# A change to a kernel

A Trainium2 kernel in Tile. Each change is traced through the code before it is run; then its result is given, and at the end why.

## The inputs

From the reference program:

~~~python
kernel_name = 'mk_macaron_d1_jaxref_r8_0da64a'
_drawn_inputs = setup_inputs
def setup_inputs(seed: int=0):
    np.random.seed(seed)
    _w = jnp.asarray
    def _L0_attn_setup():
        import jax, jax.numpy as jnp
        import numpy as np
        BATCH, SEQ, D_EMBED, N_HEADS, D_HEAD = (1, 256, 128, 16, 64)
        MASK_VAL = 10000000000.0
        key = jax.random.key(seed)
        ks = jax.random.split(key, 5)
        s = 1.0 / np.sqrt(D_EMBED).astype(np.float32)
        return {'x': jax.random.normal(ks[0], (BATCH, SEQ, D_EMBED), jnp.float32), 'W_Q': jax.random.normal(ks[1], (N_HEADS, D_HEAD, D_EMBED), jnp.float32) * s, 'W_K': jax.random.normal(ks[2], (N_HEADS, D_HEAD, D_EMBED), jnp.float32) * s, 'W_V': jax.random.normal(ks[3], (N_HEADS, D_HEAD, D_EMBED), jnp.float32) * s, 'W_O': jax.random.normal(ks[4], (N_HEADS, D_EMBED, D_HEAD), jnp.float32) * s}
    _L0_attn_in = _L0_attn_setup()
    def _L0_ffn_setup():
        import jax, jax.numpy as jnp
        import numpy as np
        NEG_INF = jnp.float32(-1000000000.0)
        def _router(x, Wr, br, top_k=2):
            logits = jnp.einsum('bsd,de->bse', x, Wr) + br
            _, top_idx = jax.lax.top_k(logits, top_k)
            num_experts = logits.shape[-1]
            mask = jnp.any(top_idx[..., None] == jnp.arange(num_experts), axis=-2)
            sparse_logits = jnp.where(mask, logits, NEG_INF)
            weights = jax.nn.softmax(sparse_logits, axis=-1)
            return (weights, top_idx, mask)
        key = jax.random.key(seed)
        ks = jax.random.split(key, 8)
        B, S, D, E, H = (4, 256, 128, 8, 512)
        sd = 1.0 / np.sqrt(D)
        sh = 1.0 / np.sqrt(H)
        x = jax.random.normal(ks[0], (B, S, D), dtype=jnp.float32)
        Wr = jax.random.normal(ks[1], (D, E), dtype=jnp.float32) * sd
        br = jnp.zeros((E,), dtype=jnp.float32)
        W1 = jax.random.normal(ks[2], (E, D, H), dtype=jnp.float32) * sd
        b1 = jnp.zeros((E, H), dtype=jnp.float32)
        W2 = jax.random.normal(ks[3], (E, H, D), dtype=jnp.float32) * sh
        b2 = jnp.zeros((E, D), dtype=jnp.float32)
        return {'x': x, 'Wr': Wr, 'br': br, 'W1': W1, 'b1': b1, 'W2': W2, 'b2': b2}
    _L0_ffn_in = _L0_ffn_setup()
    _d = {'L0_attn_x': _L0_attn_in['x'], 'L0_attn_W_Q': _L0_attn_in['W_Q'], 'L0_attn_W_K': _L0_attn_in['W_K'], 'L0_attn_W_V': _L0_attn_in['W_V'], 'L0_attn_W_O': _L0_attn_in['W_O'], 'L0_ffn_Wr': _L0_ffn_in['Wr'], 'L0_ffn_br': _L0_ffn_in['br'], 'L0_ffn_W1': _L0_ffn_in['W1'], 'L0_ffn_b1': _L0_ffn_in['b1'], 'L0_ffn_W2': _L0_ffn_in['W2'], 'L0_ffn_b2': _L0_ffn_in['b2']}
    _x0 = _d['L0_attn_x']
    _d['L0_attn_x'] = jax.random.normal(jax.random.fold_in(jax.random.key(seed), 1), (8, 512, 128), dtype=_x0.dtype)
    del _x0
    return _d
def setup_inputs(seed=0):
    import zlib
    import numpy as np
    out = dict(_drawn_inputs(seed))
    spreads = {'L0_ffn_br': (0.0, 0.1), 'L0_ffn_b1': (0.0, 0.1), 'L0_ffn_b2': (0.0, 0.1)}
    factors = {}
    for name, (base, spread) in spreads.items():
        noise = np.random.default_rng([zlib.crc32(name.encode()), seed]).standard_normal(out[name].shape)
        drawn = base * np.exp(spread * noise) if base else spread * noise
        out[name] = jnp.asarray(drawn.astype(out[name].dtype))
    for name, factor in factors.items():
        out[name] = (out[name] * factor).astype(out[name].dtype)
    return out
~~~

## The kernel

This version passes the check below. Parts that the changes do not touch are left out, as marked.

~~~python
from contextlib import ExitStack, contextmanager, nullcontext
import concourse.bass as bass
import concourse.tile as tile
from concourse import bass_isa, mybir
from concourse._compat import with_exitstack
F32 = mybir.dt.float32
F16 = mybir.dt.float16
BF = mybir.dt.bfloat16
I32 = mybir.dt.int32
AF = mybir.ActivationFunctionType
ALU = mybir.AluOpType
AX = mybir.AxisListType
PSUM = bass.MemoryType.PSUM
DRAM = bass.MemoryType.DRAM
NB, SEQ, D = 8, 512, 128
NH, DH = 16, 64
NE, HID = 8, 512
TS = SEQ // 128
WCOLS = 4 * HID
# ... lines 20 to 23 left out
FIRST, LAST = 0, NB - 1
# ... lines 25 to 28 left out
def drain(steps):
    for _ in steps:
        pass
class Kernel:
    def __init__(self, ctx, tc, a):
        self.ctx, self.tc, self.nc, self.a = ctx, tc, tc.nc, a
        self.groups = 0
# ... lines 36 to 47 stand in the diff
        nc.gpsimd.memset(maskf, 0.0)
        nc.gpsimd.affine_select(
            out=maskf, in_=maskf, pattern=[[-1, 128]], compare_op=ALU.is_ge,
            fill=-(2.0 ** 100), base=0, channel_multiplier=1,
        )
        self.mask = c.tile([128, 512], BF, name="mask")
# ... lines 54 to 61 left out
        self.lowb = c.tile([128, 128], BF, name="lowb")
        nc.vector.tensor_copy(self.lowb, low)
        self.onesb = c.tile([128, 128], BF, name="onesb")
        nc.vector.memset(self.onesb, 1.0)
        self.center = c.tile([128, 128], F32, name="center")
# ... lines 67 to 71 left out
        self.onesp = c.tile([1, 128], F32, name="onesp")
# ... lines 73 to 86 left out
        self.jf = c.tile([24, 64], F32, name="jf")
        nc.vector.tensor_copy(self.jf, ji)
        pi = c.tile([24, 1], I32, name="pi")
        nc.gpsimd.iota(pi, pattern=[[0, 1]], base=0, channel_multiplier=1)
        self.later = c.tile([24, 2], F32, name="later")
        for k in range(2):
            nc.vector.tensor_scalar(
                self.later[:, k : k + 1], pi, float(NE * (k + 1)), -1.0, ALU.is_ge, ALU.mult
            )
# ... lines 96 to 101 stand in the diff
        nc.vector.tensor_scalar(
            self.pick, self.jf[:, 0:NE], self.pf, 1.0 / D, ALU.is_equal, ALU.mult
        )
    def warm_up(self):
        ps = self.mtile([128, 2 * D], "ps_0")
        for _ in range(20):
            self.nc.tensor.matmul(ps, lhsT=self.zero[:, 0:D], rhs=self.zero, start=True, stop=True)
    def pools(self):
        self.small = self.pool("small", 4)
        self.mid = self.pool("mid", 2)
        self.xp = self.pool("x", 5)
        self.rowp = self.pool("rows", 7)
        self.pm = self.pool("pm", 2, space=PSUM)
        self.psS = self.pool("psS", 2, space=PSUM)
        self.psH = self.pool("psH", 1, space=PSUM)
        self.psZ = self.pool("psZ", 2, space=PSUM)
        self.pyf = self.pool("pyf", 1, space=PSUM)
        self.routep = self.pool("routep", 1)
        self.top = self.pool("top", 1)
        self.bx = self.pool("bx", 2)
# ... lines 122 to 128 stand in the diff
        self.A = self.c.tile([128, 2, NH, D], F16, name="A")
        self.wv = self.c.tile([128, 2, NH * DH], F16, name="wvs")
        self.wo = self.c.tile([128, 2, 8, D], F16, name="wos")
        self.room = {
            k: self.dram.tile([max(8 * len(p) + NE - 1 for p in v) * 128, 2 * D], F16, name="xs" + k)
            for k, v in ROOM.items()
        }
    def mtile(self, shape, name):
        return self.pm.tile(shape, F32, name=name, tag="m")
    def rtile(self, shape, name):
        if self.wide:
            return self.mtile(shape, name)
        return self.psH.tile(shape, F32, name=name, tag="h")
    def all_max(self, cols, name):
        ar = self.c.tile([128, cols.shape[1]], F32, name=name + "ar")
        self.nc.gpsimd.partition_all_reduce(ar, cols, 128, bass_isa.ReduceOp.max)
        return ar
    def powers(self, m, p, r):
        nc = self.nc
        nc.vector.tensor_scalar(m, m, 2.0 ** -100, None, ALU.max)
        nc.vector.tensor_scalar(
            p.bitcast(I32), m.bitcast(I32), 0x7F800000, None, ALU.bitwise_and
        )
        nc.vector.reciprocal(r, p)
    def split(self, hi, lo, w, scale):
        nc = self.nc
        nc.scalar.activation(hi, w, AF.Copy, scale=scale)
        nc.vector.scalar_tensor_tensor(lo, w, scale, hi, ALU.mult, ALU.subtract)
    def load_x(self, b, again=False):
        t = self.xp.tile([128, TS, D], F32, name="x")
        src = self.x2d[b] if again else self.a["x"][b].rearrange("(t p) d -> p t d", p=128)
        self.nc.sync.dma_start(out=t, in_=src)
        self.x[b] = t
    def load_weights(self, st):
        nc, a = self.nc, self.a
        w = {}
        w["wr"] = st.tile([128, NE], F32, name="wr")
        w["br"] = st.tile([1, NE], F32, name="br")
        w["b1"] = st.tile([3 * NE, HID], F32, name="b1")
        w["b2"] = st.tile([3 * NE, D], F32, name="b2")
        nc.sync.dma_start(out=w["wr"], in_=a["Wr"])
        nc.sync.dma_start(out=w["br"], in_=a["br"])
        nc.sync.dma_start(out=w["b1"], in_=a["b1"].unsqueeze(0).to_broadcast([3, NE, HID]))
# ... lines 172 to 186 stand in the diff
        w["wq"] = st.tile([DH, NH, D], F32, name="wq")
        w["wk"] = st.tile([DH, NH, D], F32, name="wk")
        nc.sync.dma_start(out=w["wq"], in_=a["WQ"].rearrange("a h e -> h a e"))
        nc.sync.dma_start(out=w["wk"], in_=a["WK"].rearrange("a h e -> h a e"))
    def load_last_weights(self, st, w):
        nc, a = self.nc, self.a
        w["wv"] = st.tile([128, NH * DH], F32, name="wv", tag="w10")
        w["wo"] = st.tile([128, 8, D], F32, name="wo", tag="w11")
        nc.sync.dma_start(out=w["wv"], in_=a["WV"])
        nc.sync.dma_start(out=w["wo"], in_=a["WO"].rearrange("(g p) e -> p g e", p=128))
    def maximum(self, out, src):
        self.nc.vector.tensor_reduce(out, src, AX.X, ALU.max, apply_absolute_value=True)
    def third(self, k, parts, w):
        nc = self.nc
        nc.scalar.copy(parts, w)
        if k < 2:
            nc.vector.scalar_tensor_tensor(
                w, parts, self.later[:, k : k + 1], w, ALU.mult, ALU.add
# ... lines 205 to 314 stand in the diff
                h = 4 * g + j
                nc.tensor.matmul(
# ... lines 317 to 327 stand in the diff
        r = c.tile([128, 3], F32, name="r_a")
        self.powers(ar[:, 0:3], p, r)
        self.rho = c.tile([128, 1], F32, name="rho")
        nc.vector.tensor_scalar(self.rho, p[:, 2:3], 2.0 ** -10, 1.0, ALU.mult, ALU.max)
# ... lines 332 to 338 left out
        nc.vector.tensor_scalar(self.u_a, p[:, 2:3], 2.0 ** -8, rr, ALU.mult, ALU.mult)
        nc.vector.tensor_scalar(self.u_a, self.u_a, rr, None, ALU.mult)
        self.u_o = c.tile([128, 1], F32, name="u_o")
# ... lines 342 to 352 stand in the diff
        with self.tc.high_priority(offset=1500) if self.urgent else nullcontext():
            st = self.small.tile([128, n, 6], F32, name=f"bst{n}", bufs=3 if n == TS else 1)
            mv = self.small.tile([128, n, 2], F32, name=f"bmv{n}", bufs=3 if n == TS else 1)
            for i, b in enumerate(seqs):
                for t in range(TS):
                    nc.vector.bn_stats(st[:, TS * i + t, :], self.x[b][:, t, :])
            for t in range(n):
                nc.vector.bn_aggr(mv[:, t, :], st[:, t, :])
            v, r, t2 = (
                self.small.tile([128, n], F32, name=f"{k}{n}", bufs=3 if n == TS else 1)
                for k in ("lnv", "lnr", "lnt")
            )
            g = nc.vector if self.early else g
            g.tensor_scalar(v, mv[:, :, 1], EPS, None, ALU.add)
            g.tensor_scalar(
                r.bitcast(I32), v.bitcast(I32), -0.5, float(0x5F3759DF), ALU.mult, ALU.add
            )
            for _ in range(3):
                g.tensor_tensor(t2, r, r, ALU.mult)
                g.tensor_tensor(t2, t2, v, ALU.mult)
                g.tensor_scalar(t2, t2, -0.5, 1.5, ALU.mult, ALU.add)
                g.tensor_tensor(r, r, t2, ALU.mult)
            if shift:
                g.tensor_tensor(t2, v, r, ALU.mult)
                g.tensor_tensor(mv[:, :, 0], mv[:, :, 0], t2, ALU.subtract)
                g.tensor_scalar(r, r, 4.0, None, ALU.mult)
            else:
                g.tensor_tensor(r, r, self.rho.to_broadcast([128, n]), ALU.mult)
        return {
            b: (mv[:, TS * i : TS * i + TS, 0:1], r[:, TS * i : TS * i + TS])
            for i, b in enumerate(seqs)
        }
    def norm(self, b, st):
        nc, x, g = self.nc, self.x[b], self.nc.gpsimd
        mean, r = st[b]
        with self.tc.high_priority(offset=1500) if self.urgent else nullcontext():
            xn = self.mid.tile([128, TS, D], F32, name="xn")
            shape = [128, TS, D]
# ... lines 391 to 400 left out
    def enter(self, piece, i, b, st=None):
        nc = self.nc
        xn = self.norm(b, st or self.stats([b], shift=True))
        rows = self.rowp.tile([128, TS, 2, D], F16, name="rows")
        piece["rows"].append(rows)
        nc.scalar.copy(rows[:, :, 0, :], xn)
        e = nc.vector if self.early else nc.gpsimd
        e.tensor_tensor(rows[:, :, 1, :], xn, rows[:, :, 0, :], ALU.subtract)
        xt = self.mid.tile([128, TS, 2, D], F16, name="xrt", bufs=3)
        self.last_enter = nc.sync.dma_start_transpose(
            xt.rearrange("p t l d -> p (t l) d"), rows.rearrange("p t l d -> p (t l d)")
        ).ins
        piece["xrt", i] = xt
    def logits(self, piece, i, b):
        nc, xt = self.nc, piece["xrt", i]
        ps = self.rtile([128, TS, NE], "ps_r")
        for t in range(TS):
            for k, (wl, xl) in enumerate(((0, 0), (1, 0), (0, 1))):
                nc.tensor.matmul(
                    ps[:, t, :], lhsT=xt[:, t, xl, :], rhs=self.wr[:, wl, :],
                    start=(k == 0), stop=(k == 2),
                )
        nc.vector.tensor_scalar(
            piece["logits"][:, TS * i : TS * i + TS, :], ps, self.u_r, None, ALU.mult
        )
    def open_piece(self, seqs, name):
        T = TS * len(seqs)
        nblk = 2 * T + NE - 1
        lp = self.routep
        piece = {
            "seqs": seqs, "T": T, "nblk": nblk, "rows": [], "name": name,
            "logits": lp.tile([128, T, NE], F32, name="lg" + name),
# ... lines 433 to 435 left out
            "sel": lp.tile([3 * NE, nblk], BF, name="sel" + name),
# ... lines 437 to 441 left out
    def clear(self, k, first, last):
        r = self.room[k][first * 128 : last * 128, :].rearrange("(p r) c -> p r c", p=128)
        self.nc.sync.dma_start(
            out=r, in_=self.zero.unsqueeze(1).to_broadcast([128, last - first, 2 * D])
        )
    def behind(self, ins):
        return nullcontext() if ins is None else self.tc.issue_after(ins)
    def top_two(self, L, T):
        nc, tp = self.nc, self.top
        shape = [128, T, NE]
        r8 = self.r8.unsqueeze(1).to_broadcast(shape)
        m = [tp.tile([128, T], F32, name=f"tm{k}") for k in range(2)]
        oh = [tp.tile(shape, F32, name=f"oh{k}") for k in range(2)]
        v = tp.tile(shape, F32, name="tv")
        iv = tp.tile([128, T], F32, name="ti")
        src = L
        for k in range(2):
            nc.vector.tensor_reduce(m[k], src, AX.X, ALU.max)
            nc.vector.tensor_tensor(v, src, m[k].unsqueeze(2).to_broadcast(shape), ALU.is_equal)
            nc.vector.tensor_tensor(v, v, r8, ALU.mult)
            nc.vector.tensor_reduce(iv, v, AX.X, ALU.max)
            nc.vector.tensor_tensor(oh[k], r8, iv.unsqueeze(2).to_broadcast(shape), ALU.is_equal)
            if k == 0:
# ... lines 465 to 471 stand in the diff
        ex = tp.tile([128, 3, T], F32, name="ex")
        nc.vector.tensor_tensor(ex[:, 0, :], m[0], mm, ALU.subtract)
        nc.vector.tensor_tensor(ex[:, 1, :], m[1], mm, ALU.subtract)
        nc.vector.tensor_scalar(ex[:, 2, :], mm, -1.0, NEG, ALU.mult, ALU.add)
        nc.scalar.activation(ex, ex, AF.Exp)
        den = tp.tile([128, T], F32, name="tden")
# ... lines 478 to 498 stand in the diff
            pool, tag = ((self.psS, "s"), (self.psZ, "z"))[n // 2 % 2]
            hps = pool.tile([128, 512], F32, name="hps", tag=tag)
            for k, (wl, xl) in enumerate(PAIRS):
                nc.tensor.matmul(
                    hps, lhsT=w[:, wl * 512 + q * 128 : wl * 512 + q * 128 + 128],
# ... lines 504 to 513 stand in the diff
        for n in range(count):
            if n + 2 < count:
                h[n + 2] = first(n + 2)
            e, q = divmod(n, 4)
            w = weights(e)
            if q == 0:
# ... lines 520 to 526 stand in the diff
            for t in range(TS):
                for k, (wl, hl) in enumerate(PAIRS):
                    c = 1024 + wl * 512 + q * 128
                    nc.tensor.matmul(
                        y[:, t, :], lhsT=h[n][:, hl, t * 128 : t * 128 + 128],
                        rhs=w[:, c : c + 128], start=False, stop=(q == 3 and k == 2 and t == TS - 1),
# ... lines 533 to 552 stand in the diff
                    i, before.name,
                    mybir.DependencyInfo(
                        mybir.DependencyClass.NoSync, mybir.DependencyReason.DATA
                    ),
                    reason="in_order",
                )
            self.queued[i.engine] = i
    def dispatch(self, piece):
        nc, tc = self.nc, self.tc
        T, nblk, L = piece["T"], piece["nblk"], piece["logits"]
        tp = self.top
        shape = [128, T, NE]
        m, oh, r8 = self.top_two(L, T)
        M = tp.tile([128, T + 1, NE], BF, name="tM")
        nc.vector.tensor_tensor(M[:, 0:T, :], oh[0], oh[1], ALU.add)
        nc.vector.memset(M[:, T, :], 0.0)
        yield
        ps = self.rtile([128, T + 1, NE], "ps_k")
        nc.tensor.matmul(ps, lhsT=self.lowb, rhs=M, start=True, stop=False)
# ... lines 572 to 581 left out
        wide = nb.unsqueeze(1).to_broadcast([128, NE, NE])
# ... lines 583 to 585 left out
        v = tp.tile(shape, F32, name="tv")
        R = tp.tile(shape, F32, name="tl2")
        nc.vector.tensor_tensor(R, ps[:, 0:T, :], base.unsqueeze(1).to_broadcast(shape), ALU.add)
        pf = tp.tile([128, T, 2], F32, name="pf")
        for k in range(2):
            nc.vector.tensor_tensor(v, oh[k], R, ALU.mult)
            nc.vector.tensor_reduce(pf[:, :, k], v, AX.X, ALU.add)
        nc.vector.tensor_copy(piece["pos"], pf)
        ti = tp.tile([128, NE, NE], F32, name="ttri2")
        nc.vector.tensor_tensor(ti, self.tri, wide, ALU.mult)
        incl = tp.tile([128, NE], F32, name="incl")
        nc.vector.tensor_reduce(incl, ti, AX.X, ALU.add)
        K = 3 * NE
        ge = tp.tile([K, nblk, NE], BF, name="ge")
        nc.vector.tensor_tensor(
            ge, self.jf[:, 0:nblk].unsqueeze(2).to_broadcast([K, nblk, NE]),
            incl[0:K, :].unsqueeze(1).to_broadcast([K, nblk, NE]), ALU.is_ge,
        )
        ef = tp.tile([K, nblk], F32, name="ef")
# ... lines 605 to 612 stand in the diff
        yield from self.dispatch(piece)
        yield
        group = f"scatter{self.groups}"
        self.groups += 1
        for t in range(T):
            for k in range(2):
                ins = nc.gpsimd.indirect_dma_start(
# ... lines 620 to 624 left out
                ins = ins.ins
                tc.declare_no_dep(ins, group=group, reason="the rows written are distinct")
                tc.add_to_no_dep_group(group, ins)
            yield
    def fetch(self, piece, j):
# ... lines 630 to 646 left out
        wt = self.bw.tile([128, WCOLS], F16, name="wt")
        ins = nc.sync.dma_start(
# ... lines 649 to 656 left out
        wt, xt, c = piece["wt", j], piece["xt", j // 4], j % 4 * 128
        hps = (self.psS if self.wide else self.psH).tile(
            [128, 4, 128], F32, name="hps", tag="s" if self.wide else "h"
        )
# ... lines 661 to 674 left out
    def blocks(self, piece):
        nc = self.nc
        nblk = piece["nblk"]
        drain(piece["send"])
# ... lines 679 to 711 left out
    def combine(self, piece, i, b, t):
        nc, x = self.nc, self.x[b]
        drain(piece["work"])
# ... lines 715 to 749 left out
        self.tp = self.pool("tp", 3)
    def attn_in(self, b):
        nc = self.nc
        xn = self.norm(b, self.stats([b], shift=False))
        rows = self.mid.tile([128, 2, TS, D], F16, name="arow")
        nc.scalar.copy(rows[:, 0], xn)
        e = nc.vector if self.early else nc.gpsimd
        last = e.tensor_tensor(rows[:, 1], xn, rows[:, 0], ALU.subtract)
        xt = self.ap.tile([128, 2, SEQ], F16, name="axt")
        nc.sync.dma_start_transpose(
            xt.rearrange("p l (t d) -> p (l t) d", d=128), rows.rearrange("p l t d -> p (l t d)")
        )
        return {"b": b, "xt": xt, "last": last.ins}
# ... lines 763 to 770 left out
        ps = self.mtile([128, 512], "ps_v")
# ... lines 772 to 777 left out
        ps = ps.rearrange("p (h d) -> p h d", d=DH)
# ... lines 779 to 782 left out
        ps = self.mtile([128, 512], "ps_y")
# ... lines 784 to 799 left out
        ps = self.psS.tile([128, 512], F32, name="ps_s", tag="s")
# ... lines 801 to 870 left out
    def attn_out(self, s, i):
        nc, b = self.nc, s["b"]
        ps = self.mtile([128, D], "ps_o")
        n = 0
        for half in range(2):
            for c in range(4):
                for wl, zl in PAIRS:
                    nc.tensor.matmul(
                        ps, lhsT=s["zT", half][:, i, zl * 4 + c, :],
# ... lines 880 to 884 left out
        nc.vector.scalar_tensor_tensor(
            x[:, i, :], ps, self.u_o, x[:, i, :], ALU.mult, ALU.add
# ... lines 887 to 889 left out
    def run(self):
        nc = self.nc
        self.early = True
        self.wide = True
# ... lines 894 to 896 left out
        p1 = [self.open_piece(s, f"a{i}") for i, s in enumerate(FFN1)]
        p2 = [self.open_piece(s, f"b{i}") for i, s in enumerate(FFN2)]
        where1 = {b: (p, i) for p in p1 for i, b in enumerate(p["seqs"])}
        where2 = {b: (p, i) for p in p2 for i, b in enumerate(p["seqs"])}
        where2[LAST] = None
# ... lines 902 to 942 stand in the diff
        for h in range(2):
            self.project(seqs[0], h)
        self.early = False
        self.wide = False
        N = NB * 8
        events, paced = [], []
        def at(t, f, *args):
            events.append((t, f, args))
        def pace(gen, units, t0, t1):
            paced.append([gen, units, t0, t1, 0])
        def tick(t):
            events.sort(key=lambda e: e[0])
            while events and events[0][0] <= t:
                _, f, args = events.pop(0)
# ... lines 957 to 971 left out
        def enter(p, i, b):
            with self.behind(self.pool_gate):
                self.enter(p, i, b)
# ... lines 975 to 979 left out
        def send(p, t, t0, t1):
# ... lines 981 to 1008 left out
        for n in range(N + 1):
            b, hp = divmod(n, 8)
            s = seqs.get(b)
            b1, hp1 = divmod(n + 1, 8)
# ... lines 1013 to 1037 left out
        for i, b in enumerate(p2[2]["seqs"]):
            drain(self.finish(p2[2], i, b))
        for t in range(TS):
            self.attn_out(seqs[LAST], t)
        self.early = True
        ends["rows"].clear()
        self.enter(ends, 0, LAST)
        self.logits(ends, 0, LAST)
        wts = {}
        def fetched(e):
            if e not in wts:
                wts[e] = self.bw.tile([128, WCOLS], F16, name="wt")
                with self.behind(self.wdma[-1]):
                    nc.sync.dma_start(out=wts[e], in_=self.wd[e])
            return wts[e]
# ... lines 1053 to 1059 stand in the diff
        nc.sync.dma_start(
            out=self.a["out"][LAST].rearrange("(t p) d -> p t d", p=128), in_=self.x[LAST]
        )
@with_exitstack
def macaron(ctx: ExitStack, tc: tile.TileContext, a):
    Kernel(ctx, tc, a).run()
def kernel(**inputs):
    import numpy as np
    import concourse.bacc as bacc
    from concourse.bass_utils import run_bass_kernel_spmd
    i = {k: np.asarray(v) for k, v in inputs.items()}
    host = {
# ... lines 1072 to 1074 left out
        "WV": i["L0_attn_W_V"].reshape(NH * DH, D).T,
# ... lines 1076 to 1095 left out
~~~

## The check

Each version is built for the chip and then run in the instruction-level simulator with its race detector on. The run must end, and the outputs must be finite and agree with the reference within bounds. A version can fail by a data race, a semaphore race, a deadlock, NaN or inf, wrong values, a read of memory that it has not written, or a refusal by the build. The simulator fills memory that was never written with NaN and refuses most reads of bytes that still belong to an earlier tile. Tile gives a tile its slot at its first write; tiles of one tag take their slots in the order in which the code first writes them, while other ready work may be reordered; a deadlock over slots is found when the kernel is built.

## Change 1, to the kernel above

~~~diff
--- before.py
+++ after.py
@@ -36,12 +36,16 @@
         self.wdma = []
         self.pool_gate = None
         self.queued = {}
+        self.pulse = []
     def pool(self, name, bufs, **kw):
         return self.ctx.enter_context(self.tc.tile_pool(name=name, bufs=bufs, **kw))
     def constants(self):
         nc = self.nc
         c = self.pool("const", 1)
         self.c = c
+        self.lift = c.tile([128, 2], F32, name="lift")
+        nc.vector.memset(self.lift[:, 0:1], 2.0 ** 3)
+        nc.vector.memset(self.lift[:, 1:2], 2.0 ** 12)
         self.zero = c.tile([128, 2 * D], F16, name="zero")
         nc.vector.memset(self.zero, 0.0)
         maskf = c.tile([128, 128], F32, name="maskf")
@@ -96,6 +100,14 @@
         nc.vector.tensor_scalar(pi, pi, NE - 1, None, ALU.bitwise_and)
         self.pf = c.tile([24, 1], F32, name="pf")
         nc.vector.tensor_copy(self.pf, pi)
+        nc.vector.tensor_scalar(pi, pi, NE - 2, None, ALU.bitwise_and)
+        pe = c.tile([24, 1], F32, name="pe")
+        nc.vector.tensor_copy(pe, pi)
+        self.pair = c.tile([24, NE // 2], F32, name="pair")
+        nc.vector.tensor_scalar(
+            self.pair, self.jf[:, 0:NE].rearrange("p (g k) -> p g k", k=2)[:, :, 0], pe, None,
+            ALU.is_equal,
+        )
         self.one_hot = c.tile([3 * NE, NE], BF, name="one_hot")
         nc.vector.tensor_scalar(self.one_hot, self.jf[:, 0:NE], self.pf, None, ALU.is_equal)
         self.pick = c.tile([3 * NE, NE], BF, name="pick")
@@ -122,7 +134,7 @@
         self.bw = self.pool("bw", 5)
         self.bh = self.pool("bh", 4)
         self.by = self.pool("by", 2)
-        self.gp = self.pool("gp", 4)
+        self.gp = self.pool("gp", 3)
         self.dram = self.pool("dram", 1, space=DRAM)
         self.x = {}
         self.x2d = self.dram.tile([NB, 128, TS, D], F32, name="x2d")
@@ -172,15 +184,13 @@
         nc.sync.dma_start(out=w["b2"], in_=a["b2"].unsqueeze(0).to_broadcast([3, NE, D]))
         w["w1"] = [st.tile([128, 2, HID], F32, name=f"w1{g}", tag=f"w1{g}") for g in range(4)]
         w["w2"] = [st.tile([128, 2, 4, D], F32, name=f"w2{g}") for g in range(4)]
-        for g in range(4):
-            e = slice(2 * g, 2 * g + 2)
-            nc.sync.dma_start(out=w["w1"][g], in_=a["W1"][e].rearrange("e d h -> d e h"))
-        self.load_w2(w, 0)
+        self.load_pair(w, 0)
         return w
-    def load_w2(self, w, g):
-        self.nc.sync.dma_start(
-            out=w["w2"][g],
-            in_=self.a["W2"][2 * g : 2 * g + 2].rearrange("e (q p) d -> p e q d", p=128),
+    def load_pair(self, w, g):
+        nc, a, e = self.nc, self.a, slice(2 * g, 2 * g + 2)
+        nc.sync.dma_start(out=w["w1"][g], in_=a["W1"][e].rearrange("e d h -> d e h"))
+        nc.sync.dma_start(
+            out=w["w2"][g], in_=a["W2"][e].rearrange("e (q p) d -> p e q d", p=128)
         )
     def load_more_weights(self, st, w):
         nc, a = self.nc, self.a
@@ -205,110 +215,101 @@
             )
     def bound(self, out, junk, w):
         return self.nc.scalar.activation(junk, w, AF.Abs, accum_out=out).ins
-    def scale(self, cols, name, lift, p, s):
-        nc = self.nc
-        ar = self.all_max(cols, name)
-        m = self.c.tile([128, 1], F32, name=name + "m")
-        nc.vector.tensor_reduce(m, ar, AX.X, ALU.max)
-        self.powers(m, p, s)
-        nc.vector.tensor_scalar(s, s, lift, None, ALU.mult)
-    def weights(self, st, w, ends):
+    def first_steps(self, st, w, ends):
         nc, c = self.nc, self.c
         self.wd = self.dram.tile([NE, 128, WCOLS], F16, name="wd")
-        wst = [st.tile([128, 2, WCOLS], F16, name=f"wst{g}") for g in range(4)]
-        mx = st.tile([128, 9], F32, name="mx")
-        mxr = st.tile([128, 1], F32, name="mxr")
-        s = c.tile([128, 3], F32, name="s_f")
-        p = c.tile([128, 3], F32, name="p_f")
-        b1 = st.tile([3 * NE, HID], BF, name="b1s")
+        w["st"] = [st.tile([128, 2, WCOLS], F16, name=f"wst{g}") for g in range(4)]
+        w["b1s"] = st.tile([3 * NE, HID], BF, name="b1s")
+        w["b1m"] = st.tile([128, 1], F32, name="b1m")
+        w["hot"] = [c.tile([3 * NE, 2], BF, name=f"hot{g}") for g in range(4)]
         self.b2 = c.tile([3 * NE, D], BF, name="b2s")
-        b2 = st.tile([3 * NE, D], BF, name="b2p")
-        self.wr = c.tile([128, 2, NE], F16, name="wrs")
-        self.u_r = c.tile([128, 1], F32, name="u_r")
-        nc.vector.memset(mx[:, 4:5], 0.0)
-        self.maximum(mx[0:NE, 4:5], w["b1"][0:NE])
-        self.third(0, b1, w["b1"])
+        self.u_y = c.tile([128, 4], F32, name="u_y")
+        s_y = c.tile([128, 4], F32, name="s_y")
+        w["sy"] = s_y
+        nc.vector.memset(w["b1m"], 0.0)
+        self.maximum(w["b1m"][0:NE, :], w["b1"][0:NE])
+        self.third(0, w["b1s"], w["b1"])
         self.enter(ends, 0, FIRST)
         for g in range(1, 4):
-            self.load_w2(w, g)
-        nc.vector.tensor_scalar(mx[0:NE, 4:5], mx[0:NE, 4:5], 1.0 / D, None, ALU.mult)
-        ps_r = self.mtile([128, NE], "ps_wr")
-        nc.tensor.matmul(ps_r, lhsT=self.center, rhs=w["wr"], start=True, stop=False)
-        nc.tensor.matmul(ps_r, lhsT=self.onesp, rhs=w["br"], start=False, stop=True)
-        self.third(1, b1, w["b1"])
-        self.third(2, b1, w["b1"])
-        def w1_bound(g):
-            self.maximum(mx[:, g : g + 1], w["w1"][g].rearrange("p e h -> p (e h)"))
-        def w2_bound(g):
-            self.bound(
-                mx[:, 5 + g : 6 + g], wst[g][:, 0, 1024:2048],
-                w["w2"][g].rearrange("p e q d -> p (e q d)"),
-            )
-        where = [(self.psS, "s"), (self.psS, "s"), (self.psZ, "z"), (self.psZ, "z"),
-                 (self.psH, "h"), (self.pyf, "y"), (self.pm, "m"), (self.psZ, "z")]
+            self.load_pair(w, g)
+        self.third(1, w["b1s"], w["b1"])
+        ps = self.mtile([128, NE], "ps_wr")
+        nc.tensor.matmul(ps, lhsT=self.center, rhs=w["wr"], start=True, stop=False)
+        nc.tensor.matmul(ps, lhsT=self.onesp, rhs=w["br"], start=False, stop=True)
+        mx = st.tile([128, 2], F32, name="mxr")
+        self.maximum(mx[:, 0:1], ps)
+        nc.vector.tensor_scalar(mx[:, 1:2], w["b1m"], 1.0 / D, None, ALU.mult)
+        self.third(2, w["b1s"], w["b1"])
+        m = self.all_max(mx, "r")
+        w["b1m"] = m[:, 1:2]
+        p = c.tile([128, 1], F32, name="p_r")
+        s = c.tile([128, 1], F32, name="s_r")
+        self.powers(m[:, 0:1], p, s)
+        nc.vector.tensor_scalar(s, s, 2.0 ** 5, None, ALU.mult)
+        self.u_r = c.tile([128, 1], F32, name="u_r")
+        nc.vector.tensor_scalar(self.u_r, p, 2.0 ** -7, None, ALU.mult)
+        self.wr = c.tile([128, 2, NE], F16, name="wrs")
+        self.split(self.wr[:, 0, :], self.wr[:, 1, :], ps, s)
+    def pair_weights(self, st, w, g):
+        nc, c, wst = self.nc, self.c, w["st"][g]
+        mx = st.tile([128, 2], F32, name="mx", bufs=2)
+        self.maximum(mx[:, 0:1], w["w1"][g].rearrange("p e h -> p (e h)"))
+        self.bound(mx[:, 1:2], wst[:, 0, 1024:2048], w["w2"][g].rearrange("p e q d -> p (e q d)"))
+        yield
         w1c = []
-        def center(e):
-            pool, tag = where[e]
-            ps = pool.tile([128, HID], F32, name="ps_w1", tag=tag)
+        for k in range(2):
+            ps = self.mtile([128, HID], "ps_w1")
             nc.tensor.matmul(
-                ps, lhsT=self.center, rhs=w["w1"][e // 2][:, e % 2, :], start=True, stop=False
+                ps, lhsT=self.center, rhs=w["w1"][g][:, k, :], start=True, stop=False
             )
             nc.tensor.matmul(
-                ps, lhsT=self.pick[:, e : e + 1].to_broadcast([3 * NE, 128]), rhs=b1,
-                start=False, stop=True,
+                ps, lhsT=self.pick[:, 2 * g + k : 2 * g + k + 1].to_broadcast([3 * NE, 128]),
+                rhs=w["b1s"], start=False, stop=True,
             )
             w1c.append(ps)
-        def w1_split(e):
-            we = wst[e // 2][:, e % 2]
-            self.split(we[:, 0:512], we[:, 512:1024], w1c[e], s[:, 0:1])
-        def w2_split(e):
-            we = wst[e // 2][:, e % 2]
+        m = self.all_max(mx, f"f{g}")
+        nc.vector.tensor_tensor(m[:, 0:1], m[:, 0:1], w["b1m"], ALU.max)
+        p = c.tile([128, 2], F32, name=f"p_f{g}")
+        s = c.tile([128, 2], F32, name=f"s_f{g}")
+        self.powers(m, p, s)
+        nc.vector.tensor_tensor(s, s, self.lift, ALU.mult)
+        yield
+        for k in range(2):
+            self.split(wst[:, k, 0:512], wst[:, k, 512:1024], w1c[k], s[:, 0:1])
+            if k == 0:
+                s_y = w["sy"][:, g : g + 1]
+                nc.vector.tensor_scalar(s_y, s[:, 0:1], 4.0, s[:, 1:2], ALU.mult, ALU.mult)
+                nc.vector.tensor_scalar(
+                    w["hot"][g], self.one_hot[:, 2 * g : 2 * g + 2], s_y[0 : 3 * NE, :], None,
+                    ALU.mult,
+                )
+                nc.vector.tensor_scalar(
+                    self.u_y[:, g : g + 1], p[:, 0:1], 2.0 ** -18, p[:, 1:2], ALU.mult, ALU.mult
+                )
+            yield
+        for k in range(2):
             self.split(
-                we[:, 1024:1536], we[:, 1536:2048],
-                w["w2"][e // 2][:, e % 2].rearrange("p q d -> p (q d)"), s[:, 1:2],
-            )
-            if e % 2 == 1:
-                g = e // 2
+                wst[:, k, 1024:1536], wst[:, k, 1536:2048],
+                w["w2"][g][:, k].rearrange("p q d -> p (q d)"), s[:, 1:2],
+            )
+            if k == 1:
                 self.last_wd = nc.sync.dma_start(
-                    out=self.wd[2 * g : 2 * g + 2].rearrange("e p c -> p e c"), in_=wst[g]
+                    out=self.wd[2 * g : 2 * g + 2].rearrange("e p c -> p e c"), in_=wst
                 ).ins
-        w1_bound(0)
-        self.maximum(mxr, ps_r)
-        self.scale(mxr, "r", 2.0 ** 5, p[:, 2:3], s[:, 2:3])
-        self.split(self.wr[:, 0, :], self.wr[:, 1, :], ps_r, s[:, 2:3])
-        nc.vector.tensor_scalar(self.u_r, p[:, 2:3], 2.0 ** -7, None, ALU.mult)
-        for e in range(7):
-            center(e)
-            if e % 2 == 1:
-                w1_bound(e // 2 + 1)
-        for k in range(3):
-            self.third(k, b2, w["b2"])
-        self.scale(mx[:, 0:5], "f0", 2.0 ** 3, p[:, 0:1], s[:, 0:1])
-        w2_bound(0)
-        w2_bound(1)
-        self.logits(ends, 0, FIRST)
-        for e in range(3):
-            w1_split(e)
-        center(7)
-        w2_bound(2)
-        w1_split(3)
-        w2_bound(3)
-        self.scale(mx[:, 5:9], "f1", 2.0 ** 12, p[:, 1:2], s[:, 1:2])
-        for e in range(4, 8):
-            w1_split(e)
-        self.u_y = c.tile([128, 1], F32, name="u_y")
-        nc.vector.tensor_scalar(
-            self.u_y, p[:, 0:1], 2.0 ** -18, p[:, 1:2], ALU.mult, ALU.mult
-        )
-        s_y = c.tile([128, 1], F32, name="s_y")
-        nc.vector.tensor_scalar(s_y, s[:, 0:1], 4.0, s[:, 1:2], ALU.mult, ALU.mult)
-        nc.vector.tensor_scalar(self.b2, b2, s_y[0 : 3 * NE, :], None, ALU.mult)
-        w2_split(0)
-        return [wst[e // 2][:, e % 2] for e in range(NE)], w2_split
+            yield
+    def pairs_done(self, w):
+        nc, K = self.nc, 3 * NE
+        v = self.c.tile([K, 4], F32, name="syv")
+        nc.vector.tensor_tensor(v, self.pair, w["sy"][0:K, :], ALU.mult)
+        self.s_y = self.c.tile([K, 1], F32, name="sye")
+        nc.vector.tensor_reduce(self.s_y, v, AX.X, ALU.add)
+        self.hot = self.c.tile([K, NE], BF, name="hot")
+        nc.vector.tensor_scalar(self.hot, self.one_hot, self.s_y, None, ALU.mult)
     def attn_weights(self, st, w):
         nc, c = self.nc, self.c
         A = [st.tile([128, 8, D], F32, name="A32", tag=f"w1{2 + g}") for g in range(2)]
         mx = st.tile([128, 6], F32, name="mx2")
+        self.load_last_weights(st, w)
         for g in range(4):
             ps = self.mtile([128, 4, D], "ps_a")
             for j in range(4):
@@ -317,11 +318,15 @@
                     ps[:, j, :], lhsT=w["wk"][:, h, :], rhs=w["wq"][:, h, :], start=True, stop=True
                 )
             nc.scalar.copy(A[g // 2][:, g % 2 * 4 : g % 2 * 4 + 4, :], ps)
+            yield
         for g in range(4):
             Ag = A[g // 2][:, g % 2 * 4 : g % 2 * 4 + 4]
             self.maximum(mx[:, 2 + g : 3 + g], Ag.rearrange("p h d -> p (h d)"))
+            if g % 2 == 1:
+                yield
         self.maximum(mx[:, 0:1], w["wv"])
-        self.maximum(mx[:, 1:2], w["wo"].rearrange("p g e -> p (g e)"))
+        self.bound(mx[:, 1:2], self.wo[:, 0], w["wo"].rearrange("p g e -> p (g e)"))
+        yield
         ar = self.all_max(mx, "a")
         nc.vector.tensor_reduce(ar[:, 2:3], ar[:, 2:6], AX.X, ALU.max)
         p = c.tile([128, 3], F32, name="p_a")
@@ -342,11 +347,17 @@
         nc.vector.tensor_scalar(
             self.u_o, p[:, 0:1], 2.0 ** -19, p[:, 1:2], ALU.mult, ALU.mult
         )
-        self.split(self.wv[:, 0], self.wv[:, 1], w["wv"], s[:, 0:1])
+        yield
         for g in range(2):
             h = slice(8 * g, 8 * g + 8)
             self.split(self.A[:, 0, h], self.A[:, 1, h], A[g], s[:, 2:3])
-        self.split(self.wo[:, 0], self.wo[:, 1], w["wo"], s[:, 1:2])
+            yield
+        self.split(self.wv[:, 0], self.wv[:, 1], w["wv"], s[:, 0:1])
+        yield
+        nc.scalar.activation(self.wo[:, 0], w["wo"], AF.Copy, scale=s[:, 1:2])
+        nc.gpsimd.tensor_scalar(w["wo"], w["wo"], s[:, 1:2], None, ALU.mult)
+        nc.gpsimd.tensor_tensor(self.wo[:, 1], w["wo"], self.wo[:, 0], ALU.subtract)
+        yield
     def stats(self, seqs, shift):
         nc, g = self.nc, self.nc.gpsimd
         n = TS * len(seqs)
@@ -465,7 +476,7 @@
                 src = tp.tile(shape, F32, name="tl2")
                 nc.vector.scalar_tensor_tensor(src, oh[0], -3e38, L, ALU.mult, ALU.add)
         return m, oh, r8
-    def shares(self, m, T, out):
+    def shares(self, m, oh, T, out):
         nc, tp = self.nc, self.top
         mm = tp.tile([128, T], F32, name="mm")
         nc.vector.tensor_scalar(mm, m[0], NEG, None, ALU.max)
@@ -478,21 +489,31 @@
         nc.vector.tensor_tensor(den, ex[:, 0, :], ex[:, 1, :], ALU.add)
         nc.vector.scalar_tensor_tensor(den, ex[:, 2, :], NE - 2.0, den, ALU.mult, ALU.add)
         nc.vector.reciprocal(den, den)
-        nc.vector.tensor_scalar(den, den, self.u_y, None, ALU.mult)
         for k in range(2):
-            nc.vector.tensor_tensor(out[:, :, k], ex[:, k, :], den, ALU.mult)
-    def dense(self, b, piece, weights):
+            nc.vector.tensor_tensor(ex[:, k, :], ex[:, k, :], den, ALU.mult)
+        if out is None:
+            return ex
+        v = tp.tile([128, T, NE], F32, name="tv")
+        u = tp.tile([128, T], F32, name="ti")
+        for k in range(2):
+            nc.vector.tensor_tensor(
+                v.rearrange("p t (g k) -> p t g k", k=2),
+                oh[k].rearrange("p t (g k) -> p t g k", k=2),
+                self.u_y.unsqueeze(1).unsqueeze(3).to_broadcast([128, T, 4, 2]), ALU.mult,
+            )
+            nc.vector.tensor_reduce(u, v, AX.X, ALU.add)
+            nc.vector.tensor_tensor(out[:, :, k], ex[:, k, :], u, ALU.mult)
+    def dense(self, b, piece, weights, hot):
         nc, x = self.nc, self.x[b]
         xt = piece["xrt", 0]
         m, oh, _ = self.top_two(piece["logits"], TS)
-        w2 = self.top.tile([128, TS, 2], F32, name="w2")
-        self.shares(m, TS, w2)
+        ex = self.shares(m, oh, TS, None)
         shape = [128, TS, NE]
-        wt = self.top.tile(shape, F32, name="wts")
+        share = self.top.tile(shape, F32, name="share")
         for k in range(2):
-            wide = w2[:, :, k : k + 1].to_broadcast(shape)
+            wide = ex[:, k, :].unsqueeze(2).to_broadcast(shape)
             nc.vector.tensor_tensor(oh[k], oh[k], wide, ALU.mult)
-        nc.vector.tensor_tensor(wt, oh[0], oh[1], ALU.add)
+        nc.vector.tensor_tensor(share, oh[0], oh[1], ALU.add)
         def first(n):
             e, q = divmod(n, 4)
             w = weights(e)
@@ -504,10 +525,11 @@
                     rhs=xt[:, :, xl, :], start=(k == 0), stop=(k == 2),
                 )
             h = self.bh.tile([128, 2, 512], F16, name="h")
-            nc.scalar.activation(h[:, 0, :], hps, AF.Relu)
-            nc.vector.scalar_tensor_tensor(
+            a = nc.scalar.activation(h[:, 0, :], hps, AF.Relu)
+            d = nc.vector.scalar_tensor_tensor(
                 h[:, 1, :], hps, 0.0, h[:, 0, :], ALU.max, ALU.subtract
             )
+            self.pulse.append((a.ins, d.ins))
             return h
         count = 4 * NE
         h = {n: first(n) for n in range(2)}
@@ -520,7 +542,7 @@
                 pool, tag = ((self.pyf, "y"), (self.psH, "h"))[e % 2]
                 y = pool.tile([128, TS, D], F32, name="yps", tag=tag)
                 nc.tensor.matmul(
-                    y, lhsT=self.one_hot[:, e : e + 1].to_broadcast([3 * NE, 128]),
+                    y, lhsT=hot(e).to_broadcast([3 * NE, 128]),
                     rhs=self.b2.unsqueeze(1).to_broadcast([3 * NE, TS, D]),
                     start=True, stop=False,
                 )
@@ -533,20 +555,35 @@
                     )
             del h[n]
             if q == 3:
-                for t in range(TS):
-                    nc.vector.scalar_tensor_tensor(
-                        x[:, t, :], y[:, t, :], wt[:, t, e : e + 1], x[:, t, :],
-                        ALU.mult, ALU.add,
+                if e % 2 == 0:
+                    wt = self.top.tile([128, TS, 2], F32, name="wt", bufs=2)
+                    nc.vector.tensor_scalar(
+                        wt, share[:, :, e : e + 2], self.u_y[:, e // 2 : e // 2 + 1], None, ALU.mult
                     )
+                if e == NE - 1 or self.early:
+                    for t in range(TS):
+                        nc.vector.scalar_tensor_tensor(
+                            x[:, t, :], y[:, t, :], wt[:, t, e % 2 : e % 2 + 1], x[:, t, :],
+                            ALU.mult, ALU.add,
+                        )
+                else:
+                    yw = self.mid.tile([128, TS, D], F32, name="xn")
+                    for t in range(TS):
+                        nc.scalar.activation(
+                            yw[:, t, :], y[:, t, :], AF.Copy, scale=wt[:, t, e % 2 : e % 2 + 1]
+                        )
+                    nc.gpsimd.tensor_tensor(x, x, yw, ALU.add)
             yield
     @contextmanager
-    def in_order(self):
+    def in_order(self, *engines):
         traced = self.nc.cur_bb.bb.instructions
         last = traced[-1]
         yield
         assert traced is self.nc.cur_bb.bb.instructions
         start = next(k for k in reversed(range(len(traced))) if traced[k] is last) + 1
         for i in traced[start:]:
+            if i.engine not in engines:
+                continue
             before = self.queued.get(i.engine)
             if before is not None:
                 self.tc.add_manual_dep(
@@ -605,8 +642,10 @@
         nc.vector.tensor_reduce(ef, ge, AX.X, ALU.add)
         nc.vector.tensor_scalar(ef, ef, NE - 1.0, None, ALU.min)
         nc.vector.tensor_copy(piece["eid"], ef[0:1, :])
-        nc.vector.tensor_scalar(piece["sel"], ef, self.pf, None, ALU.is_equal)
-        self.shares(m, T, piece["w"])
+        nc.vector.tensor_scalar(
+            piece["sel"], ef, self.pf, self.s_y, ALU.is_equal, ALU.mult
+        )
+        self.shares(m, oh, T, piece["w"])
     def scatter(self, piece):
         nc, tc, T = self.nc, self.tc, piece["T"]
         assert len(piece["rows"]) == len(piece["seqs"])
@@ -902,41 +941,87 @@
         logits = self.routep.tile([128, TS, NE], F32, name="lg")
         ends = {"rows": [], "logits": logits}
         with self.tc.tile_pool(name="stage", bufs=1) as st:
-            with self.in_order():
+            PE, ACT, DVE, POOL, SP = (
+                e.engine for e in (nc.tensor, nc.scalar, nc.vector, nc.gpsimd, nc.sync)
+            )
+            with self.in_order(PE, ACT, DVE, SP):
                 self.warm_up()
                 self.load_x(FIRST)
                 w = self.load_weights(st)
-                first, w2_split = self.weights(st, w, ends)
+                self.first_steps(st, w, ends)
                 self.load_more_weights(st, w)
                 for b in (1, 2, 3, 4):
                     self.load_x(b)
-                e = 1
-                for n, _ in enumerate(self.dense(FIRST, ends, lambda e: first[e])):
-                    if n % 2 == 0 and e < NE:
-                        w2_split(e)
-                        e += 1
-            with self.behind(self.last_wd):
-                self.load_last_weights(st, w)
-            self.attn_weights(st, w)
+                pairs = [self.pair_weights(st, w, g) for g in range(4)]
+                next(pairs[0])
+                next(pairs[0])
+                for k in range(3):
+                    self.third(k, self.b2, w["b2"])
+                next(pairs[0])
+                self.logits(ends, 0, FIRST)
+                for _ in range(2):
+                    next(pairs[0])
+                next(pairs[1])
+                next(pairs[1])
+            self.early = False
+            with self.tc.high_priority(offset=3000):
+                attn = self.attn_weights(st, w)
+                def route():
+                    p = p1[0]
+                    m = self.stats(p["seqs"], shift=True)
+                    yield
+                    yield
+                    yield
+                    for i, b in enumerate(p["seqs"]):
+                        self.enter(p, i, b, m)
+                        yield
+                    yield
+                    yield
+                    for i, b in enumerate(p["seqs"]):
+                        self.logits(p, i, b)
+                    yield
+                    yield from p["send"]
+                routing = route()
+                plan = {}
+                def at(step, *when):
+                    for n in when:
+                        plan.setdefault(n, []).append(step)
+                at(pairs[1], 0, 1, 2, 3)
+                at(pairs[2], 3, 5, 8, 9, 10, 11)
+                at(pairs[3], 12, 14, 17, 18, 19, 20)
+                at(routing, 2, 3, 4, 6, 8, 12, 13, 16, 24, 26, *range(27, 32))
+                at(attn, 14, 15, 16, 17, 21, 22, 23, 25, 28, 29, 30)
+                def weights(e):
+                    return w["st"][e // 2][:, e % 2]
+                def hot(e):
+                    return w["hot"][e // 2][:, e % 2 : e % 2 + 1]
+                for n, _ in enumerate(self.dense(FIRST, ends, weights, hot)):
+                    a, d = self.pulse[max(0, n - 1)]
+                    with self.behind(a), self.behind(d):
+                        for g in plan.get(n, []):
+                            next(g, None)
+                    if n == 23:
+                        self.pairs_done(w)
+                        self.clear("a", 0, 31)
+                drain(attn)
+                drain(routing)
+            self.clear("b", 0, 47)
+            p = p1[1]
             self.urgent = False
-            self.early = False
-            for p, k in ((p1[0], "a"), (p1[1], "b")):
-                m = self.stats(p["seqs"][0:2], shift=True)
-                for i, b in enumerate(p["seqs"]):
-                    if i == 2:
-                        for later in p["seqs"][2:]:
-                            self.load_x(later)
-                        m.update(self.stats(p["seqs"][2:], shift=True))
-                    self.enter(p, i, b, m)
-                    self.logits(p, i, b)
-                with self.behind(self.last_enter):
-                    self.clear(k, 0, {"a": 31, "b": 47}[k])
-                drain(p["send"])
+            m = self.stats(p["seqs"][0:2], shift=True)
+            for i, b in enumerate(p["seqs"]):
+                if i == 2:
+                    for later in p["seqs"][2:]:
+                        self.load_x(later)
+                    m.update(self.stats(p["seqs"][2:], shift=True))
+                self.enter(p, i, b, m)
+                self.logits(p, i, b)
+            drain(p["send"])
             self.urgent = True
         self.attn_pools()
-        seqs = {}
         self.early = True
-        seqs[0] = self.attn_in(0)
+        with self.in_order(PE, ACT, DVE):
+            seqs = {0: self.attn_in(0)}
         self.pool_gate = None
         for t in range(TS):
             self.values(seqs[0], 0, t)
@@ -1053,7 +1138,7 @@
         for e in range(4):
             fetched(e)
         n = 0
-        for _ in self.dense(LAST, ends, fetched):
+        for _ in self.dense(LAST, ends, fetched, lambda e: self.hot[:, e : e + 1]):
             n += 1
             if n % 4 == 0:
                 fetched(min(n // 4 + 3, NE - 1))
~~~

### Trace

1. The diff, hunk by hunk.
   - `__init__`: adds the list `self.pulse`.
   - `constants`: adds `lift` [128,2], `pe`, and `pair` [24,4]; `pi` is masked a second time.
   - `pools`: `gp` goes from 4 to 3 bufs.
   - `load_pair` replaces the W1 loop and `load_w2`.
   - `weights` is split into `first_steps`, the generator `pair_weights` (tag `m`, tile `mx` with 2 bufs, tiles `wst0..3`) and `pairs_done`.
   - `attn_weights` becomes a generator. It loads `wv`/`wo` into tags `w10`/`w11`, and the `A32` tiles take tags `w12`/`w13`.
   - `shares` takes `oh` and a per-pair `u_y` [128,4].
   - `dense` takes `hot` and records pulses; `wt` has 2 bufs, and a Pool add can serve the tail.
   - `in_order` filters by engine.
   - `dispatch` scales `sel` by `self.s_y`.
   - `run` drives the generators from `plan`.
   - The LAST `dense` passes `self.hot`.

2. Constants. `pi` holds p & 7 and is masked with 6, giving 0,0,2,2,4,4,6,6. `self.jf[:, 0:NE]` rearranged with k=2 and index 0 gives 0,2,4,6. `is_equal` therefore marks the pair of each partition. `self.pf` was copied before the second mask, so `one_hot` and `pick` keep their values. `lift` column 0 is 8 and column 1 is 4096, the old lifts. This closes.

3. Per-pair scales. `m[:, 0:1]` is the pair's W1 maximum against `w["b1m"]`, which is the all-reduced bias bound divided by D. `s_y = s0*4*s1` and `u_y = p0*2^-18*p1`. With s0 = 8/p0 and s1 = 4096/p1, s_y is 2^17/(p0 p1). These are the old formulas taken per pair. `w["hot"][g]` is `one_hot[:, 2g:2g+2]` times s_y, so the bias matmul picks the row at the pair's scale. `self.b2` is now unscaled, written by three `third` calls before the first dense read. The values close.

4. `shares`. `v` viewed as [128,T,4,2] is `oh[k]` times `u_y` broadcast over t and k, and a sum over NE picks the chosen expert's u_y. Tiles `tv` and `ti` are taken again from `top`; `top_two` has finished with its own. Partition plus three dims is an ordinary pattern. For `out is None`, `ex` carries the unscaled shares, and `wt` applies `u_y[:, e//2]` once for each even e. Index `e % 2` picks the column. This closes.

5. Does the Pool engine meet PSUM? In `dense`, `nc.gpsimd.tensor_tensor(x, x, yw, ALU.add)` reads x and yw, both SBUF; the PSUM tile y is read by `nc.scalar.activation`. In `attn_weights` the two gpsimd lines touch `w["wo"]` and `self.wo`, SBUF again. The PSUM page of the Trainium skill bars GpSimd from PSUM, and these do not break that rule.

6. Tag `m`, two slots. `pairs[3]` takes both at n=14 (second section) and gives them up with the splits at n=17 and n=18. `attn` at n=14 wants a slot for `ps_a`. Can this close a cycle? The splits need only `ps_w1`, already computed, and `s`. No `in_order` block surrounds this stretch; the `behind` edges point back at pulses. The attn work can wait while the splits proceed.

7. Tag `w13`. `A[1]` is first written at n=16, while `w["w1"][3]` is still read by splits traced at n=17 and n=18. Those reads do not depend on `A[1]`, so the copy can wait for them. How the pool treats an old tile's reads traced after the new tile's request is not in the printed lines. This stays a small doubt about the build.

8. Does each generator run to its end? `pair_weights` has these sections:
   - 1: the bounds.
   - 2: centers, all-reduce and powers.
   - 3: W1 split k=0.
   - 4: W1 split k=1.
   - 5: W2 split k=0.
   - 6: W2 split k=1 and the `self.wd` DMA.

   The last `yield` stands inside `for k in range(2)`, so section 6 needs a sixth `next`.

9. Counting the calls.
   - `pairs[1]`: two before dense, then 0,1,2,3, so six.
   - `pairs[2]`: 3,5,8,9,10,11, six.
   - `pairs[3]`: 12,14,17,18,19,20, six.
   - `pairs[0]`: two `next`, one after the `third` loop, then `for _ in range(2)`, so five. No `at(pairs[0], ...)` exists, and neither `drain(attn)` nor `drain(routing)` nor any other drain advances it. `pairs[0]` stops at the yield after W2 split k=0.

10. What did section 6 own? For g=0 it writes `wst[:, 1, 1024:1536]` and `wst[:, 1, 1536:2048]`, and it copies `wst0` to `self.wd[0:2]`. Could another line write them? `self.bound` writes its junk to `wst[:, 0, 1024:2048]`, row 0 only. The W1 splits write columns 0 to 1023. The other pairs write `w["st"][1..3]`. Nothing printed fills row 1, columns 1024 to 2047, of `wst0`. The old code called `w2_split(1)` inside the dense loop (e=1 at n=0); that call is gone.

11. Who reads it? Dense at n=0..3 is expert 0, whose row is complete. At n=4, `divmod(4, 4)` gives e=1, q=0, and `weights(1)` is `w["st"][0][:, 1]`. The second matmul takes `rhs=w[:, c : c + 128]` with `c = 1024 + wl*512 + q*128`, so for wl=0 columns 1024 to 1151 of the unwritten half. Slice q=1 repeats this at 1152, through q=3, and the lo half likewise. `e=1` is always visited, since dense runs all eight experts. `self.wd[0]` and `self.wd[1]` also stay unwritten, and `fetched(0)` in the LAST dense reads `self.wd[0]`; the routed blocks fetch from it too.

12. Remaining places. `self.hot` and `self.s_y` come from `pairs_done` at n=23, after `pairs[3]` section 3 at n=17 has written s_y column 3. Routing's `dispatch` comes through `p["send"]`: its first part is placed at 24, behind logits, and the part reading `self.s_y` at 26. `self.clear("a", 0, 31)` is at n=23, ahead of the scatters. These hold.

13. Weighing. The certain fault is the missing sixth step of `pairs[0]`: the TensorE read at n=4 of bytes with no writer, on every schedule. The `w13` doubt of step 7 would show in the build but rests on nothing printed. The read of never-written memory is therefore the forecast.

Verdict before the run: it reads memory that it has not written, or goes out of bounds (chance of passing: 4 in 100).

### Result

The version read memory that it had not written, or went out of bounds.

~~~text
RuntimeError: Attempt to read data for sbuf tensor wst0_266 (id: 69) accessed memory that's uninitialized
~~~

## Trying a fix

Steps 8 to 11 of the trace found this fault. `wst0_266` in the message is the tile `wst0` of `pairs[0]`, whose second W2 split never ran. The loop `for _ in range(2)` can supply the missing sixth `next`, ahead of `dense`.

~~~diff
--- before.py
+++ after.py
@@ -960,5 +960,5 @@
                 next(pairs[0])
                 self.logits(ends, 0, FIRST)
-                for _ in range(2):
+                for _ in range(3):
                     next(pairs[0])
                 next(pairs[1])
~~~

The sixth `next` traces the W2 split of expert 1 and the copy of `wst0` to `self.wd[0:2]`, both before their first readers. It stops at the last `yield`, so no StopIteration arises. It takes no new tile and no PSUM slot. The build already accepted the rest; what stays open is a second fault later in the run, which the early stop would have hidden, or a value error. A pass is likely. Chance of passing: 88 in 100.

The patched version passed the check.

The run confirms that the sixth `next` cures the fault and that no second one stood behind it; the patched version was not run on a chip. The split and the store of `wst0` now join the `in_order` chain, which keeps the split ahead of the bounds of `pairs[1]` on the engines that both use; the fault itself did not ask for that order. `dense` stands outside that block, so only its data dependencies hold it behind the split. A sixth `next` from `plan`, at an n below 4, would also supply the bytes.

## Why change 1 failed

The deciding rule, that memory which was never written may as a rule not be read, comes from the check and the message; the missing writer comes from the code. Before the change, the old kernel called `w2_split(1)` at n=0 of its dense loop, ahead of expert 1's second matmul. A chip would be harmed too (not run): expert 1 would use leftover bytes, and `self.wd[0:2]`, read again by `fetched`, would never be stored.

The trace in hindsight. Steps 8 to 11 decided it, and they hold. Step 7 is mistaken where it says "`w["w1"][3]` is still read by splits traced at n=17 and n=18". Those splits read `w1c[k]`, PSUM tiles; the last reads of `w["w1"][3]` are the center matmuls in the second section of `pairs[3]` at n=14, before `A[1]` is written at n=16. The doubt repeated in step 13 was therefore closed by the code. The failing run was built and reached the simulator, so the slot doubts of steps 6 and 7 did not stop the build, and the patched version passed with those lines unchanged.

To carry over. When straight-line work is cut into a generator advanced by hand, count its yields against every `next` and plan entry of each instance, and check that the section after the last yield reached has no reader left waiting on its writes.
